# A change to a kernel

A Trainium2 kernel in raw Bass. Each change is traced through the code before it is run; then its result is given, and at the end why.

## The inputs

From the reference program:

~~~python
kernel_name = 'mk_flamingo_gated_d1_seqx_r4_28e059'
~~~

The reference program's inputs, by name, type and shape:

~~~text
x: float32 [16, 256, 512]
ctx_2048: float32 [16, 256, 512]
g_xattn: float32 [1]
g_ffn: float32 [1]
L0_xattn_time_decay: float32 [512]
L0_xattn_time_first: float32 [512]
L0_ffn_router: float32 [512, 8]
L0_ffn_w_up_gate: float32 [8, 512, 704]
L0_ffn_w_down: float32 [8, 352, 512]
L0_ffn_shared_w_up_gate: float32 [512, 2816]
L0_ffn_shared_w_down: float32 [1408, 512]
~~~

## The kernel

This version passes the check below. Parts that the changes do not touch are left out, as marked.

~~~python
from collections import namedtuple
from contextlib import ExitStack
import concourse.bass as bass
from concourse import mybir
F32, F16, U32 = mybir.dt.float32, mybir.dt.float16, mybir.dt.uint32
ALU, ACT, AX = mybir.AluOpType, mybir.ActivationFunctionType, mybir.AxisListType
P = 128
BATCH, STEPS, D = 16, 256, 512
KT = D // P
TILES = BATCH * STEPS // P
UNITS = BATCH
UT = STEPS // P
UN = UT * P
GT = 4
GROUPS = TILES // GT
NTOK = TILES * P
SEG = P + 1
E, TOPK, I, J = 8, 2, 352, 1408
CAP = -(-(NTOK * TOPK * 5) // (E * 4))
ET = CAP // P
CH = 256
EC = CAP // CH
IT = -(-I // P)
IM = [min(P, I - P * m) for m in range(IT)]
JT = J // P
EPS = 1e-5
# ... lines 27 to 43 stand in the diff
SP_N = 3
LOOP = (1, 6)
STAGE_AT = {
# ... lines 47 to 71 left out
class Unit(namedtuple("Unit", "n i")):
    @property
    def v(self):
        return 2 * self.n + self.i
    @property
    def par(self):
        return self.i % 2
    @property
    def half(self):
        return self.n + self.i // 2
    @property
    def fixed(self):
        return isinstance(self.n, int)
    def shift(self, d):
        return Unit(self.n, self.i + d)
    def exists(self):
        return not self.fixed or 0 <= self.v < UNITS
    def tile(self, k):
        return UT * self.v + k
# ... lines 91 to 103 left out
def key(u, s):
    return (u.v, s) if u.fixed else None
def build(nc, x, ctx_in, g_x, g_f, t_decay, t_first, router, w_ug, w_dn, s_ug, s_dn, out):
    es = ExitStack()
    with es:
        def sb(name, shape, dt):
            return es.enter_context(nc.sbuf_tensor(name, shape, dt))
        def pb(name, shape):
            return es.enter_context(nc.psum_tensor(name, shape, F32))
# ... lines 113 to 119 stand in the diff
        HW = JT * 2 * UN
        hreg = sb("hreg", [P, 3 * HW], F16)
        xT = sb("xT", [P, 2, 2, KT, UN], F16)
        srng = sb("srng", [P, 3, UN], F32)
        wkv = sb("wkv", [P, 7700], F32)
        wsp = hreg[:, 2 * HW:2 * HW + 2 * (1024 + 3 * D)].bitcast(F32)
# ... lines 126 to 135 left out
        def carve(words):
            a = wkv[:, at[0]:at[0] + words]
            at[0] += words
            return a
# ... lines 140 to 153 left out
        eD = [home[:, n, UW:EW].rearrange("p (j h c) -> p j h c", j=IT, h=2) for n in range(HOMES)]
        at[0] = 0
        xg = [xT[:, 0].rearrange("p h k t -> p (h k t)")[:, 2 * D * r:2 * D * (r + 1)] for r in range(2)]
        xg += [carve(D).bitcast(F16) for r in range(2)]
        xgT = carve(4 * KT * P).bitcast(F16).rearrange("p (r h k t) -> p r h k t", r=4, h=2, k=KT)
        ostage = [carve(D) for _ in range(3)]
        ehT = carve(2 * IT * P).bitcast(F16).rearrange("p (r h c) -> p r h c", r=2, h=2)
        assert at[0] == 5376
        tokt = wkv[0:E * ET, at[0]:at[0] + 2 * P].rearrange("p (s n) -> p s n", n=2)
# ... lines 163 to 168 stand in the diff
            a = acc[:, fr[0]:fr[0] + words]
            fr[0] += words
            return a
        gidx = freed(NPOS).bitcast(U32)
        didx = freed(NPOS).bitcast(U32)
        wslot = freed(NPOS)
        assert fr[0] <= FIRST_HELD * UT * D
        wst = [acc[:, 2 * EW // 2 + D * r:2 * EW // 2 + D * (r + 1)] for r in range(2)]
        assert 2 * EW // 2 + 2 * D <= SMALL
        fr[0] = SMALL
        def small(words, rows=E * ET):
            return freed(words)[0:rows]
        sel = small(E)
        own_tile = small(2 * E)
        multiples = small(ET)
        earliest = small(E)
# ... lines 185 to 193 stand in the diff
        own = small(2)
        place = small(1)
        Pm = small(NPOS)
        assert fr[0] <= HOMES * EW // 2
        sUw = wreg[:, 0:JT * 2048].bitcast(F32)
        wst += [sUw[:, D * r:D * (r + 1)] for r in range(4)]
        sums = sUw[:, 4 * D:(4 + HTILES) * D].rearrange("p (j c) -> p j c", j=HTILES)
# ... lines 201 to 224 left out
        zeros = hreg[:, 3 * HW - 2 * P:3 * HW].bitcast(F32)
# ... lines 226 to 231 left out
        slot = sb("slot", [P, 2, GT], F32)
# ... lines 233 to 237 left out
        PT = pb("PT", [P, 512])
        PR = pb("PR", [P, 512])
        PL = pb("PL", [P, 512])
        sp_waits = sem("sp_waits"); dve_waits = sem("dve_waits"); pool_waits = sem("pool_waits"); act_waits = sem("act_waits")
        tab_in = sem("tab_in"); tab_turned = sem("tab_turned")
        const_in = sem("const_in"); pmade = sem("pmade"); tabs = sem("tabs")
        exps = sem("exps"); consts = sem("consts"); rhi = sem("rhi"); rlo = sem("rlo")
        x_in = [[sem(f"x_in{p}{k}") for k in range(UT)] for p in range(2)]; v_in = [sem(f"v_in{r}") for r in range(2)]
        bn_done = [sem(f"bn{n}") for n in range(2)]; inv_done = [sem(f"inv{n}") for n in range(2)]
        k_norm = sem("k_norm"); k_turned = sem("k_turned"); v_turned = sem("v_turned"); v_used = sem("v_used")
        ek_ready = sem("ek_ready"); k2_ready = sem("k2_ready")
        d_used = sem("d_used"); scanned_d = sem("scanned_d"); summed_d = sem("summed_d"); nd_ready = sem("nd_ready")
        carried = sem("carried"); scanned = sem("scanned"); summed = sem("summed")
        rcp_done = sem("rcp_done"); y_done = sem("y_done"); y_turned = sem("y_turned"); x2_done = sem("x2_done")
        xln_ready = sem("xln_ready"); xhi_ready = sem("xhi_ready"); xlo_ready = sem("xlo_ready")
        xhl_stored = [sem(f"xhl_stored{r}") for r in range(2)]
        x_turned = [sem(f"x_turned{r}") for r in range(2)]
        logits_ready = sem("logits_ready"); logits_taken = sem("logits_taken"); top_steps = sem("top_steps")
        wu_in = [sem(f"wu_in{r}") for r in range(JT)]
        wd_in = [sem(f"wd_in{r}") for r in range(JT)]
        wu_sc = sem("wu_sc"); wu_hi = sem("wu_hi"); wu_lo = sem("wu_lo")
        wd_sc = sem("wd_sc"); wd_hi = sem("wd_hi"); wd_lo = sem("wd_lo")
        up_ready = sem("up_ready"); silu_done = sem("silu_done"); h_ready = sem("h_ready")
        hhi_ready = sem("hhi_ready"); hlo_ready = sem("hlo_ready")
        down_ready = sem("down_ready"); down_added = sem("down_added")
        rsteps = sem("rsteps"); pos_ready = sem("pos_ready"); diff_ready = sem("diff_ready"); wexp_ready = sem("wexp_ready")
        tr_steps = sem("tr_steps")
# ... lines 265 to 271 stand in the diff
            if w < EARLY * WCH:
                return w % 2, 16 * (w // 2 + 1)
            n = w - EARLY * WCH
            return 2 + n % 4, 16 * (n // 4 + 1)
        def chunks_at(t):
            n, m = divmod(t - 1, ET)
            if not 0 <= n < E - EARLY:
                return []
            return [(n + EARLY, q) for q in range(WCH) if (q // 2 if q < 6 else q - 3) == m]
        ew_in = [sem(f"ew_in{r}") for r in range(6)]
        ew_hi = sem("ew_hi"); ew_lo = sem("ew_lo")
# ... lines 283 to 289 stand in the diff
            return acc[:, bass.ds(c * D, D)]
        block = es.enter_context(nc.Block())
        x_rows, ctx_rows, out_rows = (t.rearrange("b t d -> (b t) d") for t in (x, ctx_in, out))
# ... lines 293 to 299 stand in the diff
            if m >= SP_N:
                return n - SP_N + 1
# ... lines 302 to 305 left out
        def _(sp):
            def wait_alone(s, v):
                sp.wait_ge(s, v)
                sp.sem_inc(sp_waits, 1)
            def load_x(u, k):
                c = u.tile(k)
                sp.dma_start(acc_tile(c), x_rows[bass.ds(c * P, P), :]).then_inc(x_in[u.par][k], 16)
            def load_ctx(c, r):
                sp.dma_start(ctxb[r], ctx_rows[bass.ds(c * P, P), :]).then_inc(v_in[r], 16)
            def load_u(m):
                for g in range(2):
                    sp.dma_start(ust[m][:, g], ug_v[:, g, m]).then_inc(wu_in[m], 16)
            def load_d(j):
                sp.dma_start(dst[j], dn_v[:, j]).then_inc(wd_in[j], 16)
            def turn_and_store(u, k):
# ... lines 321 to 326 left out
                sp.dma_start(xhl_d[bass.ds(c * P, P), :], x16[k]).then_inc(xhl_stored[k], 16)
            def start_sums(u):
                wait_alone(down_added, UT * u.v + UT)
                sp.dma_start(moe_d[bass.ds(u.v * UN, UN), :].rearrange("(j p) d -> p j d", p=P),
                             acc[:, bass.ds(u.v * UT * D, UT * D)].rearrange("p (j d) -> p j d", j=UT)).then_inc(moe_started, 16)
            def load_chunk(e, q):
                w = WCH * e + q
                r = chunk_home(w)[0]
                if e < EARLY and w >= 2:
                    sp.wait_ge(ew_lo, w - 1)
                elif w >= EARLY * WCH + 4:
                    sp.wait_ge(ew_lo, w - 3)
                if q < 2 * KT:
                    k, g = q // 2, q % 2
                    sp.dma_start(wst[r][:, 0:I], w_ug[e, k * P:(k + 1) * P, g * I:(g + 1) * I]).then_inc(ew_in[r], 16)
# ... lines 342 to 348 stand in the diff
                    for v, k in tiles_at("turn_v", u, s):
                        if v.shift(1).exists():
                            wait_alone(v_turned, v.tile(k) + 1)
                            load_ctx(v.tile(k) + 2, k)
                    for m in W_LOAD_AT.get(key(u, s), ()):
                        load_u(m)
                    for v, k in tiles_at("split_x", u, s):
                        turn_and_store(v, k)
                        if v.shift(2).exists():
                            if u.fixed and u.v in (1, 2):
# ... lines 359 to 372 stand in the diff
            load_u(0)
            for k in range(UT):
                load_x(Unit(0, 1), k)
            for m in range(1, 4):
                load_u(m)
            unit(Unit(0, -2), 1)
            for v in range(-1, 2):
                unit(Unit(0, v))
            with sp.Fori(*LOOP) as n:
# ... lines 382 to 390 stand in the diff
                    wait_alone(eup_ready, t - 3)
                sp.dma_start_transpose(xgT[:, t % 4].rearrange("p h k t -> p (h k) t"), xg[t % 4]).then_inc(xg_turned[t % 4], 16)
            for q in range(WCH):
                load_chunk(1, q)
            sp.wait_ge(up_ready, JT * UNITS)
            for t in range(4):
                turn_slots(t)
            for t in range(2):
                for e, q in chunks_at(t):
                    load_chunk(e, q)
            for t in range(NPOS):
                if t + 4 < NPOS:
# ... lines 403 to 415 stand in the diff
            sp.wait_ge(moe_started, 16 * MOE_PARTS)
            for r in range(2):
                sp.wait_ge(xhl_stored[r], 16 * UNITS)
            sp.wait_ge(slots_sent, 16 * TOPK * TILES)
        @block.gpsimd
        def _(pool):
            made_n = [0]
            def chain(ins):
                made_n[0] += 1
                ins.then_inc(pmade, 1)
                pool.wait_ge(pmade, made_n[0])
            chain(pool.memset(ident[:, :], 0.0))
            chain(pool.affine_select(out=ident[:, :], in_=ident[:, :], compare_op=ALU.not_equal, fill=1.0, base=0,
                                     pattern=[[-1, P]], channel_multiplier=1))
            chain(pool.memset(prefw, 1.0))
            chain(pool.affine_select(out=prefw[:, 0], in_=prefw[:, 0], compare_op=ALU.is_ge, fill=0.0, base=-1,
                                     pattern=[[1, P]], channel_multiplier=-1))
            chain(pool.tensor_copy(pref[:, :, :], prefw))
            chain(pool.iota(iotae[:, :], pattern=[[1, E]], base=0, channel_multiplier=0,
                            allow_small_or_imprecise_dtypes=True))
            chain(pool.iota(rowid[:, :], pattern=[[P, TILES]], base=-NTOK, channel_multiplier=1,
                            allow_small_or_imprecise_dtypes=True))
# ... lines 438 to 442 left out
            pool.iota(zslot[:, :, 0], pattern=[[1, 2 * P]], base=0, channel_multiplier=0,
                      allow_small_or_imprecise_dtypes=True).then_inc(zeros_made, 1)
            pool.wait_ge(zeros_made, 2)
            pool.dma_start(slot_d[0:E * CAP, :].rearrange("(a b) o -> a b o", b=2 * P), zslot).then_inc(slots_zeroed, 16)
            def wait_alone(s, v):
                pool.wait_ge(s, v)
                pool.sem_inc(pool_waits, 1)
            def inv_std(n, c):
# ... lines 451 to 453 left out
                pool.tensor_scalar(ve[:, n:n + 1], mv[:, n, 1:2], EPS, None, ALU.add).then_inc(inv_done[n], 1)
# ... lines 455 to 459 left out
            def factors(c):
                first = isinstance(c, int) and c == 0
# ... lines 462 to 471 left out
                pool.tensor_tensor(nd[:, 1], ekv, e12[:, 1, :].unsqueeze(2).to_broadcast([P, KT, P]),
                                   ALU.mult).then_inc(k2_ready, 1)
            def add_den(c):
                pool.wait_ge(d_used, c + 1)
                pool.wait_ge(scanned_d, c + 1)
                pool.tensor_tensor(nd[:, 1], nd[:, 1], scan_out[:, 1, :, 0:P], ALU.add).then_inc(summed_d, 1)
            def add_num(c):
                pool.wait_ge(scanned, c + 1)
                pool.tensor_tensor(nd[:, 0], nd[:, 0], scan_out[:, 0, :, 0:P], ALU.add).then_inc(summed, 1)
            def send_slots(r, t):
                if t == 0:
                    wait_alone(rsteps, r.end)
                for k in range(TOPK):
                    pool.indirect_dma_start(
                        out=slot_d, out_offset=bass.IndirectOffsetOnAxis(ap=sidx[:, 2 * t + k:2 * t + k + 1], axis=0),
                        in_=stw[:, k, t, :], in_offset=None).then_inc(slots_sent, 16)
            def split_up_lo(m):
                pool.wait_ge(wu_hi, m + 1)
                pool.tensor_tensor(sU[:, m, :, 1], ust[m], sU[:, m, :, 0], ALU.subtract).then_inc(wu_lo, 1)
            def split_down_lo(m):
                pool.wait_ge(wd_hi, m + 1)
                pool.tensor_tensor(sD[:, m, 1], dst[m], sD[:, m, 0], ALU.subtract).then_inc(wd_lo, 1)
            def hidden_lo(u, m):
# ... lines 495 to 497 left out
                pool.tensor_tensor(hh[:, u.par, m, 1, :], srng[:, r, :], hh[:, u.par, m, 0, :], ALU.subtract).then_inc(hlo_ready, 1)
            def unit(u, first=0):
                for s in range(first, JT):
                    if not (u.fixed and u.v < 0):
                        w = u if s >= 2 else u.shift(-1)
                        if w.exists():
                            hidden_lo(w, (s - 2) % JT)
                    for v, k in tiles_at("factors", u, s):
                        factors(v.tile(k))
                    for v, k in tiles_at("den", u, s):
                        add_den(v.tile(k))
                    for v, k in tiles_at("num", u, s):
# ... lines 510 to 515 stand in the diff
                        split_up_lo(m)
                    for m in DN_LO_AT.get(key(u, s), ()):
                        split_down_lo(m)
                    if u.par == 0 and s > 7 and not (u.fixed and (u.v < 2 or u.v == UNITS - 2)):
                        for t in ((0,), (1,), (2, 3))[s - 8]:
                            send_slots(group_route(u.half - 1), t)
                    if u.fixed and u.v == UNITS - 3 and s == 10:
# ... lines 523 to 556 stand in the diff
            pool.wait_ge(slots_zeroed, 16)
            with pool.Fori(*LOOP) as n:
                for i in range(2):
                    unit(Unit(n, i))
            for v in range(2 * LOOP[1], UNITS - 1):
# ... lines 562 to 568 stand in the diff
            pool.wait_ge(slots_sent, 16 * TOPK * TILES)
            pool.dma_start(tokt, slot_d[0:E * CAP, :].rearrange("(a b) o -> a b o", b=P)).then_inc(slots_back, 16)
            pool.wait_ge(gidx_ready, 3)
# ... lines 572 to 574 left out
            pool.wait_ge(moe_started, 16 * MOE_PARTS)
            def gather_rows(t):
                if t >= 4:
                    pool.wait_ge(xg_turned[t % 4], 16 * (t // 4))
                pool.indirect_dma_start(
                    out=xg[t % 4], out_offset=None, in_=xhl_d,
                    in_offset=bass.IndirectOffsetOnAxis(ap=gidx[:, t:t + 1], axis=0)).then_inc(gathered[t % 4], 16)
# ... lines 582 to 594 stand in the diff
        def _(act):
            for n, t in enumerate((t_first, t_decay)):
                act.dma_start(tab_rows[n * KT:(n + 1) * KT, :], t.rearrange("(k c) -> k c", c=P)).then_inc(tab_in, 16)
# ... lines 598 to 601 left out
            act.activation(decay[:, :, 1], PR[:, KT:2 * KT], ACT.Exp).then_inc(exps, 1)
# ... lines 603 to 605 left out
            def wait_alone(s, v):
                act.wait_ge(s, v)
                act.sem_inc(act_waits, 1)
# ... lines 609 to 623 left out
            def exp_k(c):
# ... lines 625 to 627 left out
                act.activation(ek, PT[:, :], ACT.Exp).then_inc(ek_ready, 1)
# ... lines 629 to 653 left out
            def hidden_hi(u, m, buf):
                n = JT * u.v + m
                r = m % SP_N
                if m == 0:
# ... lines 658 to 661 left out
                    elif buf < 2:
                        act.wait_ge(down_ready, UT * (u.v - 1))
                    else:
                        act.wait_ge(wd_lo, JT)
                        act.wait_ge(moe_started, 16 * MOE_PARTS)
# ... lines 667 to 670 left out
            def unit(u, first=0, also=None):
                for s in range(first, JT):
                    for v, k in tiles_at("norm_x2", u, s):
                        norm_x2(v, k)
                    for v, k in tiles_at("norm_k", u, s):
                        norm_k(v.tile(k))
                    for v, k in tiles_at("turn_k", u, s):
                        exp_k(v.tile(k))
                        if v.fixed and v.v == 0 and k == 0:
                            gate_factors()
                    if u.fixed and u.v >= UNITS - 2:
                        if s == (6 if u.v == UNITS - 2 else 1):
                            exp_diff(LAST[u.par])
                    elif u.par == 1 and s == 8 and not (u.fixed and u.v < 0):
                        exp_diff(group_route(u.half))
                    for m in UP_HI_AT.get(key(u, s), ()):
                        split_up_hi(m)
                    for m in DN_HI_AT.get(key(u, s), ()):
                        split_down_hi(m)
                    if not (u.fixed and u.v < 0):
                        if s > 0:
                            hidden_hi(u, s - 1, buf_of(u))
                        elif not (u.fixed and u.v == 0):
                            hidden_hi(u.shift(-1), JT - 1, u.shift(-1).par)
                        hidden_silu(u, s)
                        if also is not None:
                            also(s)
            def weights_hi(e, q):
                r, n = chunk_home(WCH * e + q)
                act.wait_ge(ew_in[r], n)
                if q < 2 * KT:
                    act.activation(eU[e % HOMES][:, q % 2, 0, q // 2], wst[r][:, 0:I], ACT.Copy, scale=WS).then_inc(ew_hi, 1)
# ... lines 703 to 708 stand in the diff
            with act.Fori(*LOOP) as n:
# ... lines 710 to 716 stand in the diff
                act.wait_ge(eup_ready, t + 1)
                if t >= 2:
                    act.wait_ge(eh_turned, t - 1)
                act.activation(eh[:, t % 2, 0:I], up_set[t % 2][0][:, 0:I], ACT.Silu, scale=1.0 / WS).then_inc(esilu_done, 1)
            def expert_hi(t):
                act.wait_ge(eh_turned, t + 1)
                act.activation(ehT[:, t % 2, 0, :], PR[:, 0:IT * P], ACT.Copy).then_inc(ehhi_ready, 1)
# ... lines 724 to 730 stand in the diff
                if 1 <= t <= NPOS:
                    expert_silu(t - 1)
                if t >= 2:
                    stage_out(t - 2)
                if 1 <= t <= NPOS:
                    expert_hi(t - 1)
                for e, q in chunks_at(t):
                    weights_hi(e, q)
        @block.tensor
        def _(pe):
# ... lines 741 to 744 left out
            def turn_k(u, k):
# ... lines 746 to 751 left out
                turn(PT, kbuf).then_inc(k_turned, 1)
            def turn_v(u, k):
# ... lines 754 to 759 left out
                turn(PR, ctxb[k]).then_inc(v_turned, 1)
            def turn_y(u, k):
# ... lines 762 to 767 left out
                turn(PT, nd[:, 0].rearrange("p k t -> p (k t)")).then_inc(y_turned, 1)
            def logits(u, k):
# ... lines 770 to 775 left out
                if k == 1 and u.fixed and u.v == UNITS - 1:
                    pe.wait_ge(rsteps, LAST[0].base + LAST[0].pre + 1)
                elif k == 1 and u.par == 0 and not (u.fixed and u.v == 0):
                    r = group_route(u.half - 1)
                    pe.wait_ge(rsteps, r.base + r.pre + 1)
# ... lines 781 to 785 left out
            def positions(r, taken):
                pe.wait_ge(rsteps, r.base + r.pre)
                pe.wait_ge(logits_taken, taken)
                pe.matmul(PL[:, 0:r.nt * E], pref[:, 0, :], ohs[:, 0:r.nt, :], start=True, stop=False)
                pe.matmul(PL[:, 0:r.nt * E], pref[:, 1, :], ohx[:, 0:r.nt, :], start=False, stop=True).then_inc(pos_ready, 1)
# ... lines 791 to 811 left out
                            done += 1
                mm.then_inc(up_ready, 1)
# ... lines 814 to 822 stand in the diff
                pe.wait_ge(rsteps, r.base + r.pre + 2)
                pe.matmul(PL[0:E * ET, 0:E], pref[:, 1, 0:E * ET], ohx[:, 0, :], start=True, stop=True).then_inc(counts_ready, 1)
            def place_homes():
                pe.wait_ge(psteps, PSTEPS)
                pe.matmul(PL[0:1, E:E + NPOS], home_of, Pm, start=True, stop=True).then_inc(homes_turned, 1)
                pe.matmul(PL[0:1, E + NPOS:E + 2 * NPOS], one, Pm, start=True, stop=True).then_inc(homes_turned, 1)
            def down_block(u, j):
                if u.fixed and u.v == 0:
                    pe.wait_ge(wd_lo, j + 1)
                elif j == 0:
                    pe.wait_ge(down_added, UT * u.v)
# ... lines 834 to 840 left out
            def unit(u, first=0):
                for s in range(first, JT):
                    for v, k in tiles_at("turn_k", u, s):
                        turn_k(v, k)
                    def attend():
                        for v, k in tiles_at("turn_v", u, s):
                            turn_v(v, k)
                        for v, k in tiles_at("logits", u, s):
                            logits(v, k)
                        if u.fixed and u.v >= UNITS - 2:
                            if s == (7 if u.v == UNITS - 2 else 1):
                                positions(LAST[u.par], TILES - 1 + u.par)
                            if u.v == UNITS - 1 and s == 4:
                                count_all()
                            if u.v == UNITS - 1 and s == 8:
                                place_homes()
                        elif u.par == 1 and s == 8 and not (u.fixed and u.v < 0):
                            positions(group_route(u.half), UT * u.v + 3)
                    def attend_late():
                        for v, k in tiles_at("turn_y", u, s):
                            turn_y(v, k)
                    if u.fixed and u.v < 0:
                        attend()
                        attend_late()
                    else:
                        if u.fixed and u.v == UNITS - 1 and s == JT - 1:
                            turn_table()
                        up_pair(u, s, attend, attend_late)
                    if s > 0 and not (u.fixed and not 1 <= u.v <= FIRST_HELD):
                        down_block(u.shift(-1), s - 1)
                        if s == JT - 1:
                            down_block(u.shift(-1), s)
# ... lines 873 to 956 left out
        def _(dve):
            def wait_alone(s, v):
                dve.wait_ge(s, v)
                dve.sem_inc(dve_waits, 1)
# ... lines 961 to 1042 left out
            def hidden(u, m):
# ... lines 1044 to 1046 left out
                dve.scalar_tensor_tensor(out=srng[:, r, :], in0=PU[r][:, UN:2 * UN], scalar=HS / WS, in1=srng[:, r, :],
                                         op0=ALU.mult, op1=ALU.mult).then_inc(h_ready, 1)
            def hidden_lo(u, m, buf):
# ... lines 1050 to 1053 left out
                dve.tensor_tensor(hh[:, buf, m, 1, :], srng[:, r, :], hh[:, buf, m, 0, :], ALU.subtract).then_inc(hlo_ready, 1)
            def slot_indices():
                dve.wait_ge(slots_turned, 2)
                dve.wait_ge(moe_started, 16 * MOE_PARTS)
                dve.memset(eh[:, :, I:IT * P], 0.0)
                dve.tensor_scalar(gidx[:, :], PR[:, 0:NPOS], NTOK + 0.25, NTOK - 0.75, ALU.add, ALU.min).then_inc(gidx_ready, 1)
                dve.tensor_scalar(didx[:, :], PR[:, 0:NPOS], NTOK + 0.25, None, ALU.add).then_inc(gidx_ready, 1)
                dve.tensor_scalar(wslot[:, :], PR[:, NPOS:2 * NPOS], gates[:, 0:1], None, ALU.mult).then_inc(gidx_ready, 1)
            def pstep(n, ins):
                ins.then_inc(psteps, 1)
                wait_alone(psteps, n)
            def place_tiles():
                dve.wait_ge(cmade, CMADE)
                dve.memset(counts[:, 0:1], 0.0)
                wait_alone(counts_ready, 1)
                pstep(1, dve.tensor_tensor(filled, PL[0:E * ET, 0:E].unsqueeze(2).to_broadcast([E * ET, E, ET]),
                                           multiples.unsqueeze(1).to_broadcast([E * ET, E, ET]), ALU.is_gt))
                pstep(2, dve.tensor_reduce(counts[:, 1:1 + E], filled, AX.X, ALU.add))
                pstep(3, dve.tensor_tensor_scan(counts[:, 1 + E:1 + 2 * E], counts[:, 0:E], earliest, 0.0, ALU.add, ALU.max))
                flat = parts.rearrange("p a e -> p (a e)")
                pstep(4, dve.tensor_tensor(flat, counts[:, 1:1 + 2 * E], own_tile, ALU.add))
                pstep(5, dve.tensor_tensor(parts, parts, sel.unsqueeze(1).to_broadcast([E * ET, 2, E]), ALU.mult))
                pstep(6, dve.tensor_reduce(own, parts, AX.X, ALU.add))
# ... lines 1077 to 1086 stand in the diff
                dve.wait_ge(down_ready, c + 1)
                dve.scalar_tensor_tensor(out=acc_tile(c), in0=PX[t][:, :], scalar=gates[:, 0:1], in1=acc_tile(c),
                                         op0=ALU.mult, op1=ALU.add).then_inc(down_added, 1)
            def step(r, n, ins):
                ins.then_inc(rsteps, 1)
                wait_alone(rsteps, r.base + n)
            def tstep(r, n, ins):
                ins.then_inc(tr_steps, 1)
# ... lines 1095 to 1097 left out
            def route_choices(r):
                wait_alone(top_steps, 4 * (r.c0 + r.nt))
                vg, tg, nt = chosen(topv, r), chosen(topi, r), r.nt
                dve.tensor_tensor(wexp[:, 0, 0:nt], vg[:, 1], vg[:, 0], ALU.subtract).then_inc(diff_ready, 1)
# ... lines 1102 to 1105 left out
                for t in range(1, nt):
                    dve.tensor_tensor(ohx[:, t], ohx[:, t - 1], ohs[:, t - 1], ALU.add).then_inc(rsteps, 1)
                    dve.wait_ge(rsteps, r.base + 3 + t)
# ... lines 1109 to 1142 left out
            def unit(u, first=0, also=None):
                for s in range(first, JT):
# ... lines 1145 to 1177 left out
                    if u.fixed and u.v >= UNITS - 2:
                        if s == (5 if u.v == UNITS - 2 else 0):
                            route_choices(LAST[u.par])
                        if s == (8 if u.v == UNITS - 2 else 1):
# ... lines 1182 to 1187 stand in the diff
                        if s == 7:
                            route_choices(group_route(u.half))
                        if s == 9:
# ... lines 1191 to 1194 left out
                    elif not (u.fixed and u.v < 2):
# ... lines 1196 to 1207 left out
            def weights_lo(e, q):
                w = WCH * e + q
                r = chunk_home(w)[0]
                dve.wait_ge(ew_hi, w + 1)
                if q < 2 * KT:
                    hi, lo = (eU[e % HOMES][:, q % 2, a, q // 2] for a in range(2))
                    dve.scalar_tensor_tensor(out=lo, in0=wst[r][:, 0:I], scalar=WS, in1=hi,
                                             op0=ALU.mult, op1=ALU.subtract).then_inc(ew_lo, 1)
                else:
                    j = q - 2 * KT
# ... lines 1218 to 1225 stand in the diff
            hidden(end, JT - 1)
            hidden_lo(end, JT - 2, 2)
            hidden_lo(end, JT - 1, 2)
            def expert_hidden(t):
                dve.wait_ge(esilu_done, t + 1)
                dve.scalar_tensor_tensor(out=eh[:, t % 2, 0:I], in0=up_set[t % 2][1][:, 0:I], scalar=HS / WS,
                                         in1=eh[:, t % 2, 0:I], op0=ALU.mult, op1=ALU.mult).then_inc(eh_ready, 1)
            def expert_lo(t):
# ... lines 1234 to 1250 stand in the diff
def kernel(**inputs):
    import numpy as np
# ... lines 1253 to 1263 left out
~~~

## The check

Each version is built for the chip and then run in the instruction-level simulator with its race detector on. The run must end, and the outputs must be finite and agree with the reference within bounds. A version can fail by a data race, a semaphore race, a deadlock, NaN or inf, wrong values, a read of memory that it has not written, or a refusal by the build. The simulator fills memory that was never written with NaN and refuses most reads of bytes that still belong to an earlier tile.

## Change 1, to the kernel above

~~~diff
--- before.py
+++ after.py
@@ -27,17 +27,19 @@
 WS = 2.0 ** 7
 HS = 2.0 ** 4
 TRASH = E * CAP
+WCH = 2 * KT + IT
 NPOS = NTOK * TOPK // P + E - 1
 START = [max(0, NPOS - ET * (E - e)) for e in range(E)]
 HOMES = 3
 EARLY = 2
-EARLY_UNIT = 13
+EARLY_SLOTS = [(v, m) for v in (12, 13, 14) for m in (0, 5, 7, 10)][:WCH]
+EARLY_AT = {slot: q for q, slot in enumerate(EARLY_SLOTS)}
+EARLY_LOAD_AT = {((v, m + 1) if m + 1 < JT else (v + 1, 0)): q + 2 for q, (v, m) in enumerate(EARLY_SLOTS) if q + 2 < WCH}
 SMALL = 9728
-WCH = 2 * KT + IT
 TABS = 6
 PSTEPS = 8
 PMADE = 10
-CMADE = 10 + E - 1 + 2 * E
+CMADE = 6 + 6 + 4 + E - 1
 HELD = 3
 FIRST_HELD = UNITS - HELD
 HTILES = HELD * UT
@@ -113,7 +115,7 @@
         def sem(name):
             return es.enter_context(nc.semaphore(name))
         xhl_d = nc.dram_tensor("xhl_d", (NTOK, 2 * D), F16, kind="Internal").ap()
-        moe_d = nc.dram_tensor("moe_d", (NTOK + 2 * P, D), F32, kind="Internal").ap()
+        moe_d = nc.dram_tensor("moe_d", (NTOK + 4 * P, D), F32, kind="Internal").ap()
         slot_d = nc.dram_tensor("slot_d", (TRASH + TOPK * NTOK, 2), F32, kind="Internal").ap()
         acc = sb("acc", [P, TILES * D], F32)
         wreg = sb("wreg", [P, JT * 3 * 1024], F16)
@@ -163,6 +165,7 @@
         at[0] += 2 * P
         eh = carve(2 * IT * P).rearrange("p (r c) -> p r c", r=2)
         homes = carve(NPOS).bitcast(mybir.dt.int32)[0:1, :]
+        drains = carve(NPOS).bitcast(mybir.dt.int32)[0:1, :]
         assert at[0] <= 7700
         fr = [HOMES * EW // 2]
         def freed(words):
@@ -185,9 +188,17 @@
         places = small(NPOS)
         home_of = small(1)
         one = small(1)
-        no_home = small(NPOS, 1)
+        assert START[1:] == [ET * e - ET + 1 for e in range(1, E)]
+        home_row = small(HOMES * HOMES * ET, 1)
+        no_home = home_row[:, ET - 1:ET - 1 + NPOS]
+        landed = small(NPOS + 1, 1)
+        spare_rows = small(NPOS + 1, 1)
         spare = small(NPOS, 1)
+        spare_at = small(NPOS, 1)
         lane = small(P, 1)
+        ones = small(P, 1)
+        begins = small(NPOS * E, 1).rearrange("p (t e) -> p t e", e=E)
+        begin = small(NPOS, 1)
         filled = small(E * ET).rearrange("p (e j) -> p e j", e=E)
         counts = small(1 + 2 * E)
         parts = small(2 * E).rearrange("p (a e) -> p a e", a=2)
@@ -265,7 +276,7 @@
         slots_zeroed = sem("slots_zeroed"); zeros_made = sem("zeros_made"); slots_sent = sem("slots_sent")
         slots_back = sem("slots_back"); slots_turned = sem("slots_turned"); gidx_ready = sem("gidx_ready")
         cmade = sem("cmade"); counts_ready = sem("counts_ready"); psteps = sem("psteps")
-        homes_turned = sem("homes_turned"); homes_ready = sem("homes_ready")
+        homes_turned = sem("homes_turned"); homes_ready = sem("homes_ready"); drains_ready = sem("drains_ready")
         gathered = [sem(f"gathered{r}") for r in range(4)]
         xg_turned = [sem(f"xg_turned{r}") for r in range(4)]
         def chunk_home(w):
@@ -283,7 +294,7 @@
         eup_ready = sem("eup_ready"); esilu_done = sem("esilu_done"); eh_ready = sem("eh_ready")
         ehhi_ready = sem("ehhi_ready"); ehlo_ready = sem("ehlo_ready")
         eh_turned = sem("eh_turned"); edown_ready = sem("edown_ready"); ostaged = sem("ostaged")
-        rows_added = sem("rows_added"); moe_started = sem("moe_started")
+        rows_added = [sem(f"rows_added{r}") for r in range(2)]; moe_started = sem("moe_started")
         sums_in = sem("sums_in")
         combined = sem("combined"); out_stored = sem("out_stored")
         def acc_tile(c):
@@ -293,7 +304,7 @@
         ug_v = s_ug.rearrange("(k p) (g m c) -> p g m k c", p=P, g=2, m=JT)
         dn_v = s_dn.rearrange("(j p) c -> p j c", p=P)
         MOE_PARTS = FIRST_HELD + 1
-        EARLY_PARTS = 12
+        EARLY_PARTS = 11
         up_set = [(PU[0], PU[1]), (PU[2], PL)]
         def ring_of(u, m):
             n = JT * u.v + m
@@ -342,7 +353,7 @@
                 else:
                     j = q - 2 * KT
                     sp.dma_start(wst[r][0:IM[j], :], w_dn[e, j * P:j * P + IM[j], :]).then_inc(ew_in[r], 16)
-            def unit(u, first=0, also=None):
+            def unit(u, first=0):
                 for s in range(first, JT):
                     if s == 1 and not (u.fixed and not 2 <= u.v < FIRST_HELD + 2):
                         start_sums(u.shift(-2))
@@ -359,14 +370,14 @@
                                 sp.wait_ge(wd_lo, 5 if u.v == 1 and k == 0 else 6 if u.v == 1 else JT)
                                 sp.wait_ge(wu_lo, JT)
                             load_x(v.shift(2), k)
-                    if also is not None:
-                        also(s)
+                    if key(u, s) in EARLY_LOAD_AT:
+                        load_chunk(0, EARLY_LOAD_AT[key(u, s)])
                     for j in D_LOAD_AT.get(key(u, s), ()):
                         load_d(j)
                     if key(u, s) == (0, 7):
                         sp.wait_ge(pmade, PMADE)
-                        sp.dma_start(moe_d[NTOK - HTILES * P:NTOK + 2 * P, :].rearrange("(p a) (b c) -> p (a b) c", p=P, c=P),
-                                     zeros[:, :].unsqueeze(1).to_broadcast([P, (HTILES + 2) * KT, P])).then_inc(moe_started, 16)
+                        sp.dma_start(moe_d[NTOK - HTILES * P:NTOK + 4 * P, :].rearrange("(p a) (b c) -> p (a b) c", p=P, c=P),
+                                     zeros[:, :].unsqueeze(1).to_broadcast([P, (HTILES + 4) * KT, P])).then_inc(moe_started, 16)
             for k in range(UT):
                 load_x(Unit(0, 0), k)
                 load_ctx(k, k)
@@ -382,9 +393,11 @@
                 for i in range(2):
                     unit(Unit(n, i))
             for v in range(2 * LOOP[1], UNITS - 1):
-                if v == EARLY_UNIT:
+                if v == EARLY_SLOTS[0][0]:
                     sp.wait_ge(moe_started, 16 * EARLY_PARTS)
-                unit(Unit(0, v), 0, (lambda q: load_chunk(0, q)) if v == EARLY_UNIT else None)
+                    for q in range(2):
+                        load_chunk(0, q)
+                unit(Unit(0, v))
             def turn_slots(t):
                 sp.wait_ge(gathered[t % 4], 16 * (t // 4 + 1))
                 if t >= 4:
@@ -403,13 +416,15 @@
                     turn_slots(t + 4)
                 for e, q in chunks_at(t + 2):
                     load_chunk(e, q)
-            sp.wait_ge(rows_added, 16 * NPOS)
+            for r in range(2):
+                sp.wait_ge(rows_added[r], 16 * ((NPOS + 1 - r) // 2))
             held = FIRST_HELD * UN
             sp.dma_start(sums, moe_d[held:NTOK, :].rearrange("(j p) d -> p j d", p=P)).then_inc(sums_in, 16)
             for lo in range(0, held, held // 2):
                 sp.dma_start(out_rows[lo:lo + held // 2, :].rearrange("(p a) d -> p (a d)", p=P),
                              moe_d[lo:lo + held // 2, :].rearrange("(p a) d -> p (a d)", p=P)).then_inc(out_stored, 16)
             for c in range(FIRST_HELD * UT, TILES):
+                sp.wait_ge(combined, HTILES)
                 sp.wait_ge(down_added, c + 1)
                 sp.dma_start(out_rows[c * P:(c + 1) * P, :], acc[:, c * D:(c + 1) * D]).then_inc(out_stored, 16)
             sp.wait_ge(out_stored, 16 * (2 + HTILES))
@@ -510,6 +525,12 @@
                         add_num(v.tile(k))
                     for v, k in tiles_at("add_y", u, s):
                         inv_std(1, v.tile(k))
+                    if key(u, s) == (13, 4):
+                        expert_tables()
+                    if key(u, s) == (13, 5):
+                        place_tables()
+                    if key(u, s) == (13, 7):
+                        home_tables()
                     for v, k in tiles_at("stats_x", u, s):
                         inv_std(0, v.tile(k))
                     for m in UP_LO_AT.get(key(u, s), ()):
@@ -523,34 +544,39 @@
                         send_slots(group_route(u.half), 0)
                     if u.fixed and u.v == UNITS - 2 and s in (0, 2, 4):
                         send_slots(group_route(u.half - 1), 1 + s // 2)
-            def place_tables():
-                ready = [0]
-                def keep(ins):
-                    ready[0] += 1
-                    ins.then_inc(cmade, 1)
-                    pool.wait_ge(cmade, ready[0])
-                pool.wait_ge(moe_started, 16 * EARLY_PARTS)
+            tables = [0]
+            def keep(ins):
+                tables[0] += 1
+                ins.then_inc(cmade, 1)
+                pool.wait_ge(cmade, tables[0])
+            def count_from(out, base, pattern, lanes=0):
+                keep(pool.iota(out, pattern=pattern, base=base, channel_multiplier=lanes, allow_small_or_imprecise_dtypes=True))
+            def expert_tables():
+                pool.wait_ge(moe_started, 16 * (EARLY_PARTS + 1))
                 keep(pool.memset(sel, 1.0))
                 keep(pool.affine_select(out=sel, in_=sel, compare_op=ALU.is_ge, fill=0.0, base=0,
                                         pattern=[[-ET, E]], channel_multiplier=1))
                 keep(pool.affine_select(out=sel, in_=sel, compare_op=ALU.is_ge, fill=0.0, base=ET - 1,
                                         pattern=[[ET, E]], channel_multiplier=-1))
-                keep(pool.iota(own_tile[:, 0:E], pattern=[[ET, E]], base=0, channel_multiplier=-1,
-                               allow_small_or_imprecise_dtypes=True))
-                keep(pool.iota(own_tile[:, E:2 * E], pattern=[[-ET, E]], base=1, channel_multiplier=1,
-                               allow_small_or_imprecise_dtypes=True))
-                keep(pool.iota(multiples, pattern=[[P, ET]], base=0, channel_multiplier=0, allow_small_or_imprecise_dtypes=True))
-                keep(pool.iota(places, pattern=[[1, NPOS]], base=1, channel_multiplier=0, allow_small_or_imprecise_dtypes=True))
-                keep(pool.iota(lane, pattern=[[1, P]], base=0, channel_multiplier=0, allow_small_or_imprecise_dtypes=True))
-                keep(pool.memset(one, 1.0))
+                count_from(own_tile[:, 0:E], 0, [[ET, E]], -1)
+                count_from(own_tile[:, E:2 * E], 0, [[-ET, E]], 1)
+                count_from(multiples, 0, [[P, ET]])
+            def place_tables():
+                count_from(places, 1, [[1, NPOS]])
+                count_from(earliest, START[1] + 1 - ET, [[ET, E]])
+                keep(pool.tensor_scalar(earliest, earliest, 1.0, None, ALU.max))
+                count_from(home_row, 0, [[0, HOMES], [-1, HOMES], [0, ET]])
+                count_from(landed, -16, [[16, (NPOS + 1) // 2], [0, 2]])
+                count_from(spare_rows, 2 * P, [[0, (NPOS + 1) // 2], [P, 2]])
+            def home_tables():
+                count_from(lane, 0, [[1, P]])
+                pool.memset(ones, 1.0).then_inc(cmade, 1)
+                pool.memset(one, 1.0).then_inc(cmade, 1)
+                tables[0] += 2
                 keep(pool.memset(home_of, float((E - 1) % HOMES)))
                 for e in range(E - 2, -1, -1):
                     keep(pool.affine_select(out=home_of, in_=home_of, compare_op=ALU.is_ge, fill=float(e % HOMES),
                                             base=-ET * (e + 1), pattern=[[0, 1]], channel_multiplier=1))
-                for e in range(E):
-                    pool.memset(earliest[:, e:e + 1], float(START[e])).then_inc(cmade, 1)
-                    hi = START[e + 1] if e + 1 < E else NPOS
-                    pool.memset(no_home[:, START[e]:hi], -float(e % HOMES)).then_inc(cmade, 1)
             unit(Unit(0, -2), 1)
             for v in range(-1, 2):
                 unit(Unit(0, v))
@@ -562,7 +588,6 @@
                 unit(Unit(0, v))
             for m in (JT - 2, JT - 1):
                 hidden_lo(Unit(0, UNITS - 2), m)
-            place_tables()
             for r in LAST:
                 for t in range(UT):
                     send_slots(r, t)
@@ -582,13 +607,19 @@
             AHEAD = 7
             for t in range(AHEAD):
                 gather_rows(t)
+            pool.wait_ge(drains_ready, 1)
             for t in range(NPOS):
+                if t >= 3:
+                    n = pool.value_load(drains[0:1, t:t + 1], min_val=16, max_val=16 * NPOS)
+                    wait_alone(rows_added[(t - 1) % 2], n)
+                elif t > 0:
+                    wait_alone(rows_added[(t - 1) % 2], 16 * (1 + (t - 1) // 2))
+                if t >= 2:
+                    wait_alone(rows_added[t % 2], 16 * (t // 2))
                 pool.wait_ge(ostaged, t + 1)
-                if t > 0:
-                    wait_alone(rows_added, 16 * t)
                 pool.indirect_dma_start(
                     out=moe_d, out_offset=bass.IndirectOffsetOnAxis(ap=didx[:, t:t + 1], axis=0),
-                    in_=ostage[t % 3], in_offset=None, compute_op=ALU.add).then_inc(rows_added, 16)
+                    in_=ostage[t % 3], in_offset=None, compute_op=ALU.add).then_inc(rows_added[t % 2], 16)
                 if t + AHEAD < NPOS:
                     gather_rows(t + AHEAD)
         @block.scalar
@@ -703,6 +734,9 @@
                 else:
                     j = q - 2 * KT
                     act.activation(eD[e % HOMES][0:IM[j], j, 0], wst[r][0:IM[j], :], ACT.Copy, scale=WS).then_inc(ew_hi, 1)
+            def early_hi(v, m):
+                if (v, m) in EARLY_AT:
+                    weights_hi(0, EARLY_AT[v, m])
             unit(Unit(0, -2), 1)
             for v in range(-1, 2):
                 unit(Unit(0, v))
@@ -710,7 +744,7 @@
                 for i in range(2):
                     unit(Unit(n, i))
             for v in range(2 * LOOP[1], UNITS - 1):
-                unit(Unit(0, v), 0, (lambda q: weights_hi(0, q)) if v == EARLY_UNIT else None)
+                unit(Unit(0, v), 0, lambda m: early_hi(v, m))
             unit(Unit(0, UNITS - 1), 0, lambda q: weights_hi(1, q))
             hidden_hi(Unit(0, UNITS - 1), JT - 1, 2)
             def expert_silu(t):
@@ -724,7 +758,7 @@
             def stage_out(t):
                 act.wait_ge(edown_ready, t + 1)
                 if t >= 3:
-                    act.wait_ge(rows_added, 16 * (t - 2))
+                    act.wait_ge(rows_added[(t - 3) % 2], 16 * (1 + (t - 3) // 2))
                 act.activation(ostage[t % 3], PD[t % 2][:, :], ACT.Copy, scale=wslot[:, t:t + 1]).then_inc(ostaged, 1)
             act.wait_ge(gidx_ready, 3)
             for t in range(NPOS + 2):
@@ -814,9 +848,10 @@
             def turn_table():
                 pe.wait_ge(slots_back, 16)
                 pe.wait_ge(v_used, TILES)
-                pe.wait_ge(psteps, PSTEPS + 1)
+                pe.wait_ge(psteps, PSTEPS + 4)
                 pe.matmul(PR[:, 0:NPOS], tokt[:, :, 0], Pm, start=True, stop=False)
-                pe.matmul(PR[:, 0:NPOS], lane, spare, start=False, stop=True).then_inc(slots_turned, 1)
+                pe.matmul(PR[:, 0:NPOS], lane, spare, start=False, stop=False)
+                pe.matmul(PR[:, 0:NPOS], ones, spare_at, start=False, stop=True).then_inc(slots_turned, 1)
                 pe.matmul(PR[:, NPOS:2 * NPOS], tokt[:, :, 1], Pm, start=True, stop=True).then_inc(slots_turned, 1)
             def count_all():
                 r = LAST[1]
@@ -1077,10 +1112,17 @@
                 pstep(7, dve.scalar_tensor_tensor(out=place, in0=own[:, 0:1], scalar=0.0, in1=own[:, 1:2],
                                                   op0=ALU.is_gt, op1=ALU.mult))
                 pstep(8, dve.tensor_scalar(Pm, places, place[:, 0:1], None, ALU.is_equal))
+            def place_drains():
+                pstep(9, dve.tensor_tensor(begins, places[0:1].unsqueeze(2).to_broadcast([1, NPOS, E]),
+                                           counts[0:1, 1 + E:1 + 2 * E].unsqueeze(1).to_broadcast([1, NPOS, E]), ALU.is_equal))
+                pstep(10, dve.tensor_reduce(begin, begins, AX.X, ALU.max))
+                dve.scalar_tensor_tensor(out=drains, in0=begin, scalar=16.0, in1=landed[:, 1:1 + NPOS],
+                                         op0=ALU.mult, op1=ALU.add).then_inc(drains_ready, 1)
             def place_experts():
                 dve.wait_ge(homes_turned, 2)
-                pstep(9, dve.tensor_scalar(spare, PL[0:1, E + NPOS:E + 2 * NPOS], 1.0, -1.0, ALU.subtract, ALU.mult))
-                pstep(10, dve.scalar_tensor_tensor(out=no_home, in0=PL[0:1, E + NPOS:E + 2 * NPOS], scalar=1.0, in1=no_home,
+                pstep(11, dve.tensor_scalar(spare, PL[0:1, E + NPOS:E + 2 * NPOS], 1.0, -1.0, ALU.subtract, ALU.mult))
+                pstep(12, dve.tensor_tensor(spare_at, spare, spare_rows[:, 0:NPOS], ALU.mult))
+                pstep(13, dve.scalar_tensor_tensor(out=no_home, in0=PL[0:1, E + NPOS:E + 2 * NPOS], scalar=1.0, in1=no_home,
                                                   op0=ALU.subtract, op1=ALU.mult))
                 dve.tensor_tensor(homes, PL[0:1, E:E + NPOS], no_home, ALU.add).then_inc(homes_ready, 1)
             def add_down(c, t, PX):
@@ -1182,6 +1224,8 @@
                             route_slots(LAST[u.par])
                         if u.v == UNITS - 1 and s == 5:
                             place_tiles()
+                        if u.v == UNITS - 1 and s == 7:
+                            place_drains()
                         if u.v == UNITS - 1 and s == 9:
                             place_experts()
                     elif u.par == 1 and not (u.fixed and u.v < 0):
@@ -1218,8 +1262,11 @@
                     hi, lo = (eD[e % HOMES][0:IM[j], j, a] for a in range(2))
                     dve.scalar_tensor_tensor(out=lo, in0=wst[r][0:IM[j], :], scalar=WS, in1=hi,
                                              op0=ALU.mult, op1=ALU.subtract).then_inc(ew_lo, 1)
+            def early_lo(v, m):
+                if (v, m) in EARLY_AT:
+                    weights_lo(0, EARLY_AT[v, m])
             for v in range(2 * LOOP[1], UNITS - 1):
-                unit(Unit(0, v), 0, (lambda q: weights_lo(0, q)) if v == EARLY_UNIT else None)
+                unit(Unit(0, v), 0, lambda m: early_lo(v, m))
             unit(Unit(0, UNITS - 1), 0, lambda q: weights_lo(1, q))
             end = Unit(0, UNITS - 1)
             slot_indices()
@@ -1234,17 +1281,21 @@
                 dve.wait_ge(ehhi_ready, t + 1)
                 dve.tensor_tensor(ehT[:, t % 2, 1, :], PR[:, 0:IT * P], ehT[:, t % 2, 0, :], ALU.subtract).then_inc(ehlo_ready, 1)
             for t in range(NPOS + 1):
+                if t == 2:
+                    add_down(FIRST_HELD * UT, 0, (PT, PR))
                 if t >= 1:
                     expert_hidden(t - 1)
                     expert_lo(t - 1)
                 for e, q in chunks_at(t):
                     weights_lo(e, q)
+            add_down(FIRST_HELD * UT + 1, 1, (PT, PR))
+            wait_alone(down_added, FIRST_HELD * UT + 2)
             dve.wait_ge(sums_in, 16)
             for t in range(HTILES):
                 c = FIRST_HELD * UT + t
                 dve.tensor_tensor(acc_tile(c), sums[:, t], acc_tile(c), ALU.add).then_inc(combined, 1)
             dve.wait_ge(combined, HTILES)
-            for c in range(FIRST_HELD * UT, TILES):
+            for c in range(FIRST_HELD * UT + 2, TILES):
                 add_down(c, c % UT, (PD, (PT, PR))[c // UT % 2])
 _INS = ["x", "ctx_2048", "g_xattn", "g_ffn", "L0_xattn_time_decay", "L0_xattn_time_first", "L0_ffn_router",
         "L0_ffn_w_up_gate", "L0_ffn_w_down", "L0_ffn_shared_w_up_gate", "L0_ffn_shared_w_down"]
~~~

### Trace

1. Hunks in order.
- Constants: early chunks of expert 0 move to eleven slots in units 12 to 14. CMADE becomes 6+6+4+7 = 23.
- moe_d grows to NTOK+512 rows.
- wkv gains drains, and acc gains several small tables.
- Semaphores: drains_ready is added and rows_added is split in two. EARLY_PARTS goes from 12 to 11.
- SP: early loads by slot, wider zero fill, two final rows_added waits, a combined wait before the held output stores.
- Pool: tables move from after unit 14 into unit 13. The scatter loop gets register waits.
- ACT: early_hi, and the stage_out wait by parity.
- PE: turn_table adds a ones matmul and waits for PSTEPS+4.
- DVE: place_drains, spare_at, early_lo, and the add_down calls for tiles 26 and 27 move.

2. Constants. TILES=32, UNITS=16, ET=10, NPOS=71, JT=11, WCH=8+3=11. START is 0,1,11,...,61, so the new assert holds with 10e-9. EARLY_SLOTS runs (12,0),(12,5),(12,7),(12,10),(13,0),...,(14,7). Loads 2..10 sit at (12,1),(12,6),(12,8),(13,0),(13,1),(13,6),(13,8),(14,0),(14,1).

3. Could an SP early load block for ever? Load 2 at (12,1) waits ew_lo>=1, met by weights_lo at (12,0). Load 5 at (13,0) waits 4, met at (12,10). Load 10 at (14,1) waits 9, met at (14,0). Each wait points to a slot before it, so the printed lines show no cycle.

4. Space. A home is 5632+3072 = 8704 halves, or 4352 words. wst ends at 9728, which is SMALL. The small tables add 8+16+10+8+71+1+1+90+72+72+71+71+128+128+568+71+80+17+16+2+1+71 = 1573 words, ending at 11301, under 13056. In wkv, 5376+256+768+71+71 = 6542, under 7700. The attention buffers that share those wkv words are in left-out lines.

5. Table values. earliest is -8,2,12,...,62, then max 1 gives START+1. own_tile's second half drops its base from 1 to 0, so places stay one-based and agree. home_row[9:80] gives 0 at place 0 and -1 at places 1 to 10, matching START. The cmade increments are 6, 6, 4 and 7, total 23, equal to CMADE.

6. Spare rows. An unused place adds lane plus 256 or 384 by parity, reaching row NTOK+511, inside NTOK+512. The fill covers 768+512 = 1280 rows, ten per partition. PE waits psteps>=12, after spare (11) and spare_at (12). The operands ones [1,128] and spare_at [1,71] form a legal one-row contraction.

7. Scatter. At t=1 the full count 16 on semaphore 0 is awaited. At t=2 both semaphores must reach 16. At t=3, landed is 16: n=16 asks for position 0, and n=32, when an expert begins, asks for position 2. At t=70, landed[71] is 16*34 = 544, position 67 on semaphore 1, plus 16 on a begin for position 69. The line `wait_alone(rows_added[t % 2], 16 * (t // 2))` leaves one DMA in flight per semaphore. Adjacent tiles of one expert hold distinct tokens, and their empty slots differ by 128 rows. stage_out at t waits for exactly t-3. The final counts are 36 and 35 DMAs, sum 71.

8. DVE end. Tile 26 reads PT at t=2, and tile 27 reads PR after the loop. The PE lines that fill them are left out. `wait_alone(down_added, FIRST_HELD * UT + 2)` precedes the combine, and SP's new `sp.wait_ge(combined, HTILES)` orders the stores of the held tiles.

9. Does Pm, at words 11230 to 11301, hit unit 11's rows (11264 on) while their store is in flight? DVE writes it at (15,5). ACT's hidden_hi has a branch that waits for all MOE_PARTS, and its last call passes buffer 2 for unit 15. The silu results that DVE consumes after that put its write behind the wait, provided buf_of gives 2 there, as that call indicates. begins closes the same way.

10. moe_started. Part 1 is the zero fill, and start_sums(v) is part v+2, issued at (v+2, 1). At the start of unit 12, SP has issued parts 1 to 11 and waits 16*11 = 176, so every increment so far is accounted for. The first-two-chunk loads need only words below 9728, which belong to units 0 to 9, so they are covered.

11. What does the Pool wait for 192 prove now? The line is `pool.wait_ge(moe_started, 16 * (EARLY_PARTS + 1))` at (13,4). SP issues part 12 (unit 10) at (12,1) and part 13 (unit 11) at (13,1). Between these, the printed SP lines contain no wait on moe_started. One other wait is `wait_alone(down_added, 24)` for part 13. Unless some other wait holds part 13 back, parts 12 and 13 can be in flight together on one semaphore. The value 192 could in that case be 176 plus, for example, 10 increments of part 12 and 6 of part 13.

12. Does queue order save it? Both are issued from SP, but the Trainium skill's DMA page states that completion is not FIFO per issuing engine, and that two in-flight DMAs sharing a semaphore can satisfy a wait before the earlier one has landed. Nothing orders Pool's (13,4) wait before SP's (13,1) issue either.

13. Was this so before? SP waited 16*12 at the start of unit 13, before part 13 was issued. The later Pool wait for the same 192 was therefore exact. Lowering EARLY_PARTS and moving the SP wait to unit 12 removed that gate.

14. What depends on it? Table offset 512 is word 10240, where unit 10 begins. sel through spare_rows end at offset 349. lane is at 491..619 and ones at 619..747, so home_tables at (13,7) overwrites unit 10's accumulator words, which part 12 reads. If part 12 is late, that is also a data race. In ordinary timing part 12 has more than a unit to finish, so the values would probably be right. The fault would be in ordering.

15. Weighing. The scatter, tables and early chunks hold on the printed lines. The one wait left in doubt is Pool's wait for 192, and the overlapping write to lane and ones comes after it. A race detector would be expected to meet the semaphore first. What remains open is whether the detector treats same-queue completions as unordered, and what the hidden PE and wkv lines hold. The forecast is a semaphore race on moe_started.

Verdict before the run: it fails with a semaphore race (chance of passing: 36 in 100).

### Result

The version passed the check.

## Why change 1 passed

A near version deadlocked:

~~~text
DeadlockException: Deadlock detected!
simulate(): machine quiescent with 5 timeline(s) still parked — deadlock:
  The program has branches, so an instruction said to be still to come may never run.
  Core 0: SP is stuck at I-903 (DMACopy, kernel.py:429): down_added (Sem184) is 31 and must be >= 32. Everything found on this core that adds to it has run; DVE I-23829 (TensorScalarPtr, kernel.py:1130) is the last in program order.
  Core 0: ACT is stuck at I-23836 (EventSemaphore, just after kernel.py:762): barrier_Pool_Activation_PE_DVE_SP_release (Sem97) is 0 and must be >= 1. PL I-23845 (EventSemaphore) would add 4, but comes 1 instruction after I-23844, where PL is stuck.
[cut]
~~~

From that version to this one:

~~~diff
--- before.py
+++ after.py
@@ -1289,4 +1289,6 @@
                 for e, q in chunks_at(t):
                     weights_lo(e, q)
+            add_down(FIRST_HELD * UT + 1, 1, (PT, PR))
+            wait_alone(down_added, FIRST_HELD * UT + 2)
             dve.wait_ge(sums_in, 16)
             for t in range(HTILES):
~~~

The tail of the DVE program is where the near version broke. `FIRST_HELD * UT` is 26, so six held tiles, 26 to 31, each need one `add_down`. The change cuts the last loop to `range(FIRST_HELD * UT + 2, TILES)`, four calls, and moves tile 26 to `t == 2`. Tile 27 is left to `add_down(FIRST_HELD * UT + 1, 1, (PT, PR))`.

The near version lacks that call. Its count is 26 + 1 + 4 = 31, and the message shows SP stuck with down_added "31 and must be >= 32", with every adder already run. SP's `sp.wait_ge(down_added, c + 1)` for tile 31 can never pass. The rule comes from the code: each held tile owes one increment.

Placing the call after the loop also suits the printed use of PR by `expert_lo`, though the PE lines are left out. `wait_alone(down_added, FIRST_HELD * UT + 2)` orders the in-place adds before the combine rewrites tiles 26 and 27; the Trainium skill's VectorE page says the DRAIN does not make a same-engine read-after-write safe. SP's `sp.wait_ge(combined, HTILES)` then holds their stores. No run shows what removing either wait alone does (not run).

The trace in hindsight. Steps 11 and 15 carried the wrong forecast. Step 11 quotes `pool.wait_ge(moe_started, 16 * (EARLY_PARTS + 1))` and finds parts 12 and 13 possibly in flight together. Its count of 192 is right, and so is the overlap of `lane` and `ones` with unit 10's words from 10240 on.

That the two can be in flight together was assumed: step 15 itself left open how the checker orders DMAs of one queue. The run reported none. The DMA page says completion is not FIFO per issuing engine and that a shared semaphore can fill early when two DMAs are in flight on it; that page describes the chip and not the checker. The passing version still has this wait, and the pass does not clear it for a chip. Why the checker accepted it is not shown.

Step 8 reached the place the near run broke, but did not count. Adding 26, tile 26, tile 27 and the four calls from 28 gives exactly the 32 that SP needs. The other recounted numbers, in steps 2 to 7, hold.

To carry over. When calls are moved out of a loop whose range is shortened, count the increments of their semaphore against the last wait, and check that an in-place rewrite of the same tile waits for the moved call. The DMA page's warning is about two DMAs in flight on one semaphore, so trace every wait of the issuing engine between the two before calling a wait on it unsafe.
